# A change to a kernel

A Trainium2 kernel in raw Bass. Each change is traced through the code before it is run; then its result is given, and at the end why.

## The inputs

The reference program's inputs, by name, type and shape:

~~~text
x: float32 [16, 256, 128]
ctx_1024: float32 [16, 64, 128]
mask_BxSxS2_bf1: bool [16, 256, 64]
mask_BxS2_bf1: bool [16, 64]
L0_xattn_Wq: float32 [128, 128]
L0_xattn_Wkv: float32 [128, 256]
L0_xattn_Wo: float32 [128, 128]
L0_ffn_w_gate: float32 [384, 128]
L0_ffn_w_up: float32 [384, 128]
L0_ffn_w_down: float32 [128, 384]
L1_xattn_Wq: float32 [128, 128]
L1_xattn_bq: float32 [128]
L1_xattn_Wk: float32 [128, 128]
L1_xattn_bk: float32 [128]
L1_xattn_Wv: float32 [128, 128]
L1_xattn_bv: float32 [128]
L1_xattn_Wo: float32 [128, 128]
L1_xattn_bo: float32 [128]
L1_ffn_expert_sel: float32 [16, 128]
L1_ffn_keys: float32 [16, 128, 32]
L1_ffn_values: float32 [16, 32, 128]
L1_ffn_route_scale: float32 [1]
L2_xattn_Wq: float32 [128, 128]
L2_xattn_bq: float32 [128]
L2_xattn_Wkv: float32 [128, 256]
L2_xattn_bkv: float32 [256]
L2_xattn_Wo: float32 [128, 128]
L2_xattn_bo: float32 [128]
L2_ffn_Wg: float32 [128, 512]
L2_ffn_bg: float32 [512]
L2_ffn_Wu: float32 [128, 512]
L2_ffn_bu: float32 [512]
L2_ffn_Wd: float32 [512, 128]
L2_ffn_bd: float32 [128]
L2_ffn_Wq: float32 [128, 512]
L2_ffn_keys: float32 [4, 64, 2, 64]
L2_ffn_down_embed: float32 [512, 128]
L2_ffn_up_embed: float32 [512, 128]
L3_xattn_wq_w: float32 [128, 128]
L3_xattn_wk_w: float32 [128, 128]
L3_xattn_wv_w: float32 [128, 128]
L3_xattn_dense_w: float32 [128, 128]
L3_xattn_wq_b: float32 [128]
L3_xattn_wk_b: float32 [128]
L3_xattn_wv_b: float32 [128]
L3_xattn_dense_b: float32 [128]
L3_ffn_gate_w: float32 [8, 128]
L3_ffn_gate_bias: float32 [8]
L3_ffn_w1: float32 [8, 128, 128]
L3_ffn_w3: float32 [8, 128, 128]
L3_ffn_w2: float32 [8, 128, 128]
L3_ffn_sw1: float32 [256, 128]
L3_ffn_sw3: float32 [256, 128]
L3_ffn_sw2: float32 [128, 256]
~~~

## The kernel

This version passes the check below. Parts that the changes do not touch are left out, as marked.

~~~python
from contextlib import ExitStack
import concourse.bass as bass
import numpy as np
from concourse import mybir
F32 = mybir.dt.float32
BF16 = mybir.dt.bfloat16
U8 = mybir.dt.uint8
I16 = mybir.dt.int16
U16 = mybir.dt.uint16
U32 = mybir.dt.uint32
I32 = mybir.dt.int32
ALU = mybir.AluOpType
ACT = mybir.ActivationFunctionType
AX = mybir.AxisListType
ds = bass.ds
P = 128
B, SQ, SK, D = 16, 256, 64, 128
N_TILES = B * SQ // P
N_GROUPS = N_TILES // 4
# ... lines 20 to 34 left out
E3 = 8
TOPK3 = 2
PAIRS3 = E3 * (E3 - 1) // 2
NB3 = (B * SQ + PAIRS3 * (P - 1)) // P
ROW3 = 2 * P + 4
XS3, G3, ID3 = P, 2 * P, 2 * P + 2
PACKS = {
    "const": [("ident", P), ("kmask32", 4), ("umask", 2), ("kmask64", 2), ("vmask8", 64), ("vmask64", P),
# ... lines 43 to 52 left out
    "f3": [("f3_gate", E3), ("f3_w", E3 * 3 * P), ("f3_s1", 2 * P), ("f3_s3", 2 * P),
           ("f3_s2", 2 * P), ("f3_tri", P), ("f3_exp", E3), ("f3_pair", PAIRS3), ("f3_blk", 60), ("f3_lohi", 1),
           ("f3_tri28", PAIRS3)],
# ... lines 56 to 60 left out
def build(nc, dram):
    with ExitStack() as ctx:
# ... lines 63 to 65 left out
        def S(name):
            if name not in sems:
                sems[name] = ctx.enter_context(nc.semaphore(name))
            return sems[name]
        X = sb("X", [P, N_TILES, D])
        stats = sb("stats", [P, N_TILES, 6])
        W = {}
# ... lines 73 to 87 left out
        ident = W["ident"]
# ... lines 89 to 95 left out
        gbias3 = sb("gbias3", [P, E3])
# ... lines 97 to 106 left out
            def take(self, n, dt=F32):
                words = n if dt == F32 else (n + 1) // 2
                piece = big[:, self.at:self.at + words]
                self.at += words
                assert self.at <= self.limit
                return piece if dt == F32 else piece.bitcast(dt)[:, 0:n]
        psum = ctx.enter_context(nc.psum_tensor("psum", [P, 8, 512], F32))
        def bank(i):
            return psum[:, i, :]
# ... lines 116 to 151 left out
        def settle(eng):
            eng.sem_inc(S("settled"), 1)
        def link(eng, chain, counter):
            def step(ins):
                counter[0] += 1
                ins.then_inc(chain, 1)
                eng.wait_ge(chain, counter[0])
# ... lines 159 to 162 left out
        def ln_var_dve(dve, s, k=0):
# ... lines 164 to 170 left out
            dve.tensor_tensor(diff, me, mo, ALU.subtract).then_inc(ln, 1)
# ... lines 172 to 198 left out
        def late_var_dve(dve):
# ... lines 200 to 205 left out
            dve.tensor_tensor(late_diff, late_stats[:, :, 1], stats[:, lo:hi, 4], ALU.subtract).then_inc(ln, 1)
            dve.tensor_tensor(diff, late_stats[:, :, 1], stats[:, lo:hi, 4], ALU.subtract).then_inc(c, 1)
# ... lines 208 to 248 left out
        def normalise_act(act, s, g, j, k=0):
# ... lines 250 to 252 left out
            for t in range(GT):
                ins = act.activation(hrow[:, j, t * P:(t + 1) * P], tile_of(X, 4 * g + t), ACT.Identity,
                                     scale=rstd[:, ds(4 * g + t, 1)], bias=shifted[:, ds(4 * g + t, 1)])
            ins.then_inc(sem(s, "normed"), 1)
        def normalise(dve, s, g, j):
            dve.wait_ge(sem(s, "turned"), at(s, "turned") + g + 1)
            for t in range(GT):
                ins = dve.tensor_scalar(hrow[:, j, t * P:(t + 1) * P], tile_of(X, 4 * g + t),
                                        mean[:, ds(4 * g + t, 1)], rstd[:, ds(4 * g + t, 1)],
                                        ALU.subtract, ALU.mult)
            ins.then_inc(sem(s, "normed"), 1)
        def turn(pe, s, g, j, bank_free=None):
# ... lines 265 to 267 left out
            for t in range(GT):
                ins = pe.transpose(bank(0)[:, t * P:(t + 1) * P], hrow[:, j, t * P:(t + 1) * P], ident)
# ... lines 270 to 273 left out
        def residual(dve, s, g, src, last_sub, ready):
# ... lines 275 to 277 left out
            xg = X[:, ds(4 * g, 4), :]
            dve.tensor_tensor(xg, xg, src.rearrange("p (t n) -> p t n", t=GT), ALU.add).then_inc(sem(s, "res"), 1)
            tail_stats(dve, s, g, last_sub)
        def tail_stats(dve, s, g, last_sub):
            if not last_sub:
                dve.wait_ge(sem(s, "res"), at(s, "res") + g + 1 + 1)
                for t in range(GT):
                    late = s == "a2" and 4 * g >= EARLY
                    dve.bn_stats(late_stats[:, 4 * g + t - EARLY, :] if late else tile_of(stats, 4 * g + t),
                                 tile_of(X, 4 * g + t)).then_inc(sem(s, "bn"), 1)
                for i, op in enumerate((ALU.max, ALU.min) if s == "a0" else ()):
                    dve.tensor_reduce(ext[:, i, ds(4 * g, GT)], X[:, ds(4 * g, GT), :], AX.X, op)\
                        .then_inc(S("f0_ext"), 1)
        def stats_done(dve, s, nxt, k=0):
            dve.wait_ge(sem(s, "bn"), at(s, "bn") + ln_parts(nxt)[k][1])
            dve.sem_inc(sem(nxt, "stats"), 1)
        def bias_rows(pool, s):
            row = addrow[:, HAS_ROW[s], :]
            pool.wait_ge(S("rows"), 1)
            with pool.Fori(0, N_GROUPS) as g:
                pool.wait_ge(sem(s, "normed"), at(s, "normed") + g + 1)
                xg = X[:, ds(4 * g, 4), :]
                pool.tensor_tensor(xg, xg, row.unsqueeze(1).to_broadcast([P, GT, P]), ALU.add)\
# ... lines 301 to 359 left out
        def heads_pool(pool, L):
# ... lines 361 to 365 left out
            def rows(g):
                pool.wait_ge(sem(s, "normed"), at(s, "normed") + g + 1)
                xg = X[:, ds(4 * g, 4), :]
                pool.tensor_tensor(xg, xg, row.unsqueeze(1).to_broadcast([P, GT, P]), ALU.add)\
                    .then_inc(sem(s, "biased"), 1)
            def weights(b):
# ... lines 372 to 374 left out
                pool.tensor_tensor(
                    L.vw[b % 2].rearrange("p (q e n) -> p q e n", q=4, e=2),
                    L.V2[b // 4][:, b % 4, :].rearrange("p (q n) -> p q n", q=4).unsqueeze(2).to_broadcast([P, 4, 2, 32]),
                    W["vmask8"].rearrange("p (e n) -> p e n", e=2).unsqueeze(1).to_broadcast([P, 4, 2, 32]),
# ... lines 379 to 410 left out
        def heads_pe_ops(pe, L):
# ... lines 412 to 439 left out
            def MX(b, t):
# ... lines 441 to 451 left out
                for u in range(2):
                    rows = slice(64 * u, 64 * u + 64)
                    ins = pe.matmul(bank(1 + 2 * t + u), L.q16[b % 2][rows, t * P:(t + 1) * P],
                                    L.kbd16[rows, b].rearrange("p u n -> p (u n)"), start=True, stop=not L.keys)
                for u in range(2) if L.keys else ():
                    rows = slice(64 * u, 64 * u + 64)
                    ins = pe.matmul(bank(1 + 2 * t + u).rearrange("p (h k) -> p h k", k=SK), row64[rows, :],
                                    L.km16[rows, b * SK:(b + 1) * SK].unsqueeze(1).to_broadcast([64, 8, SK]),
                                    start=False, stop=True)
                ins.then_inc(hs("mx_ps"), 1)
            def NM(b):
# ... lines 463 to 465 left out
                for t in range(2):
                    ins = pe.transpose(bank(5)[:, t * P:(t + 1) * P], L.nm[b % 2][:, t * P:(t + 1) * P], ident)
                ins.then_inc(hs("nm_ps"), 1)
            def ST(b):
# ... lines 470 to 474 left out
                for e in range(2):
                    for r in range(4):
                        rows = slice(32 * r, 32 * r + 32)
                        pe.matmul(bank(1 + r)[:, 256 * e:256 * e + 256], L.kbd[rows, b, e * P:(e + 1) * P],
                                  L.qT[b % L.ahead][rows, :], start=True, stop=False)
                    for r in range(4):
                        rows = slice(32 * r, 32 * r + 32)
# ... lines 482 to 484 left out
            def PV(b, which):
                if which == 0:
# ... lines 487 to 492 left out
                for e in range(2):
                    for r in range(4):
                        w = W["vmask8"][:, 32 * e:32 * e + 32] if which else \
                            L.vw[b % 2][:, 64 * r + 32 * e:64 * r + 32 * e + 32]
                        ins = pe.matmul(bank(6)[32 * r:32 * r + 32, 256 * which:256 * which + 256], w,
                                        L.pt[b % 2][:, (2 * r + e) * 256:(2 * r + e + 1) * 256],
                                        start=(e == 0), stop=(e == 1))
                if which:
# ... lines 501 to 550 left out
        def heads_act_ops(act, L):
# ... lines 552 to 595 left out
            def exp(b, half):
                act.wait_ge(hs("st_ps"), hat(s, "st_ps") + b + 1)
                if half == 0 and b >= 2:
                    act.wait_ge(hs("pv"), hat(s, "pv") + b - 1)
                act.activation(L.pt[b % 2][:, 1024 * half:1024 * half + 1024],
                               psum[:, 1 + 2 * half:3 + 2 * half, :].rearrange("p c n -> p (c n)"), ACT.Exp,
                               bias=L.kmT[:, b:b + 1] if L.keys else 0.0, scale=L.scale).then_inc(hs("pt"), 1)
            def norm_half(b):
# ... lines 604 to 610 left out
                for t in (2, 3) if hf else (0, 1):
                    ins = act.activation(hrow[:, g % 2, t * P:(t + 1) * P], tile_of(X, 4 * g + t), ACT.Identity,
# ... lines 613 to 656 left out
        def heads_dve_ops(dve, L):
# ... lines 658 to 666 left out
            def keys_cos(i, src):
                dve.wait_ge(hs("k_ps"), hat(s, "k_ps") + 2 * i + 1)
                step(dve.scalar_tensor_tensor(
                    out=v(L.t1), in0=v(bank(src)), scalar=col(s + "_bk"),
                    in1=W["cosk"].unsqueeze(1).to_broadcast([P, 8, SK]), op0=ALU.add, op1=ALU.mult))
            def keys_sin(i, src):
                dve.wait_ge(hs("k_ps"), hat(s, "k_ps") + 2 * i + 2)
                step(dve.scalar_tensor_tensor(
                    out=v(L.t2), in0=v(bank(src)), scalar=col(s + "_bks"),
                    in1=W["sink"].unsqueeze(1).to_broadcast([P, 8, SK]), op0=ALU.add, op1=ALU.mult))
# ... lines 677 to 685 left out
            def masks():
                dve.wait_ge(S("ld_kmask"), 32)
                dve.tensor_scalar(L.km16, kmrow_u8[:, :], 1.0, MASKED, ALU.subtract, ALU.mult).then_inc(hs("mask"), 1)
                dve.tensor_scalar(L.kmT, kmT_u8[:, :], 1.0, MASKED, ALU.subtract, ALU.mult).then_inc(hs("mask"), 1)
            def mx(b, t):
# ... lines 691 to 696 left out
                dve.tensor_reduce(nm, psum[:, 1 + 2 * t:3 + 2 * t, :].rearrange("p c (r l k) -> p (c r) l k", r=2, k=SK),
                                  AX.X, ALU.max, negate=True).then_inc(hs("mx"), 1)
# ... lines 699 to 752 left out
        def att0_pe(pe):
            s = "a0"
            pe.sem_inc(sem(s, "turned"), 2)
# ... lines 756 to 808 left out
            def TO(g):
# ... lines 810 to 814 left out
                for t in range(GT):
                    ins = pe.transpose(bank(4)[:, t * P:(t + 1) * P], ow0[g % 2][:, t * P:(t + 1) * P], ident)
# ... lines 817 to 907 left out
        def att0_dve(dve, nxt):
            s = "a0"
            dve.sem_inc(sem(s, "res"), 1)
# ... lines 911 to 913 left out
            def mx(g):
# ... lines 915 to 917 left out
                dve.tensor_reduce(nm0[g % 2], bank(2).rearrange("p (h k) -> p h k", k=SK), AX.X, ALU.max,
                                  negate=True).then_inc(hs("mx"), 1)
            def over(g):
# ... lines 921 to 927 left out
                dve.tensor_tensor(ow0[g % 2].rearrange("p (c t n) -> p c t n", c=2, t=4), both[:, :, :, 0:64],
                                  rz.unsqueeze(3).to_broadcast([P, 2, 4, 64]), ALU.mult).then_inc(hs("ow"), 1)
            def add(g):
                dve.wait_ge(hs("o_ps"), g + 1)
                xg = X[:, 4 * g:4 * g + 4, :]
                dve.tensor_tensor(xg, xg, bank(7).rearrange("p (t n) -> p t n", t=GT), ALU.add)\
                    .then_inc(sem(s, "res"), 1)
            def first_stats(lo, hi):
                for t in range(lo, hi):
                    dve.bn_stats(stats[:, t, :], X[:, t, :]).then_inc(S("bn0"), 1)
# ... lines 938 to 948 left out
            dve.sem_inc(sem(s, "stats"), 1)
# ... lines 950 to 963 left out
            dve.sem_inc(S("f0_go"), 1)
        def att0_pool(pool):
# ... lines 966 to 971 left out
            pool.tensor_copy(vw0[:, :, :, 64], W["kmask64"].unsqueeze(1).to_broadcast([P, B, 2])).then_inc(hs("ones"), 1)
            pool.wait_ge(S("ld_mask"), 16)
            for c in range(4):
                for h in range(2):
                    pool.tensor_scalar(m16[:, 8 * c:8 * c + 8, h * SK:(h + 1) * SK],
                                       mask_u8[:, 8 * c * SK:8 * (c + 1) * SK].rearrange("p (t k) -> p t k", k=SK),
                                       1.0, MASKED, ALU.subtract, ALU.mult).then_inc(hs("mask"), 1)
            def less_max(g):
# ... lines 980 to 984 left out
                pool.tensor_tensor(mm16[g % 2].rearrange("p (h k) -> p h k", k=SK),
                                   m16[:, 4 * g:4 * g + 4, :].rearrange("p t (h k) -> p (t h) k", k=SK),
                                   nm0[g % 2].unsqueeze(2).to_broadcast([P, 8, SK]), ALU.add).then_inc(hs("kv"), 1)
            def norm(g):
# ... lines 989 to 991 left out
                for t in range(GT):
                    ins = pool.tensor_scalar(hrow[:, g % 2, t * P:(t + 1) * P], X[:, 4 * g + t, :],
                                             mean[:, 4 * g + t:4 * g + t + 1], rstd[:, 4 * g + t:4 * g + t + 1],
                                             ALU.subtract, ALU.mult)
# ... lines 996 to 1003 left out
        def f0_weights_dve(dve, part):
# ... lines 1005 to 1010 left out
            step(dve.tensor_reduce(sc, w, AX.X, ALU.max, apply_absolute_value=True))
# ... lines 1012 to 1014 left out
            dve.tensor_tensor(lev, w, inv.unsqueeze(2).to_broadcast([P, 12, QBLOCK]), ALU.mult).then_inc(S("f0_wl"), 1)
            dve.wait_ge(S("f0_wl"), part + 1)
            dve.tensor_tensor(w, lev, sc.unsqueeze(2).to_broadcast([P, 12, QBLOCK]), ALU.mult).then_inc(S("f0_wp"), 1)
        def f0_weights_pe(pe):
            for i, n in enumerate(("gate", "up", "down")):
                pe.wait_ge(S("f0_wp"), i + 1)
                for c in range(NC0):
                    ins = pe.transpose(bank(1 + i)[:, c * P:(c + 1) * P], W["f0_" + n][:, c * P:(c + 1) * P], ident)
# ... lines 1023 to 1027 left out
        def scale_of(dve, which, n, c, step):
            for i in range(n):
                w = which + i
                step(dve.tensor_reduce(qs[:, 16 + w:17 + w], amax[:, w, :], AX.X, ALU.max))
            dve.sem_inc(S("f0_pmax"), 1)
        def scale_finish(dve, which, n, k, step):
            dve.wait_ge(S("f0_gmax"), k)
            for i in range(n):
                w = which + i
# ... lines 1037 to 1060 left out
        def f0_dve(dve, a1):
# ... lines 1062 to 1064 left out
            def absmax(i, A, g):
                dve.tensor_reduce(amax[:, i, g:g + 1], A[:, g, :], AX.X, ALU.max,
                                  apply_absolute_value=True).then_inc(S("f0_am"), 1)
            dve.wait_ge(S("f0_ext"), 2 * N_GROUPS)
            bc = lambda a: a.unsqueeze(1).to_broadcast([P, 2, N_TILES])
            step(dve.tensor_tensor(normext, ext, bc(mean), ALU.subtract))
            step(dve.tensor_tensor(normext, normext, bc(rstd), ALU.mult))
            step(dve.tensor_reduce(qs[:, 16:17], normext.rearrange("p i t -> p (i t)"), AX.X, ALU.max,
                                   apply_absolute_value=True))
            dve.sem_inc(S("f0_pmax"), 1)
            scale_finish(dve, 0, 1, 1, step)
            step(dve.tensor_scalar(rlevel, rstd, inv(0), None, ALU.mult))
            def token_levels(g):
                for t in range(GT):
                    ins = dve.tensor_scalar(xq[g % 2][:, t * P:(t + 1) * P], X[:, 4 * g + t, :],
                                            mean[:, 4 * g + t:4 * g + t + 1], rlevel[:, 4 * g + t:4 * g + t + 1],
                                            ALU.subtract, ALU.mult)
# ... lines 1082 to 1103 left out
            dve.sem_inc(S("f0_next"), 1)
# ... lines 1105 to 1128 left out
            dve.sem_inc(S("f0_next"), 1)
# ... lines 1130 to 1151 left out
            dve.sem_inc(S("f0_next"), 1)
# ... lines 1153 to 1306 left out
        def f1_gates(dve, g, j):
# ... lines 1308 to 1318 left out
            dve.tensor_reduce(f1s[:, 0, :], top1[:, :, 0:MOE1_K], AX.X, ALU.add).then_inc(S("f1_g"), 1)
            dve.tensor_tensor(ga, pr, top1[:, :, MOE1_K - 1:MOE1_K].to_broadcast([P, GT, MOE1_E]), ALU.is_ge)\
# ... lines 1321 to 1327 left out
            dve.scalar_tensor_tensor(out=ga, in0=ga, scalar=rscale[:, 0:1],
                                     in1=f1s[:, 1, :].unsqueeze(2).to_broadcast([P, GT, MOE1_E]),
                                     op0=ALU.mult, op1=ALU.mult).then_inc(S("f1_g"), 1)
            dve.wait_ge(S("f1_g"), 8 * g + 8)
        def f1_pe(pe, a2):
# ... lines 1333 to 1335 left out
            def body(g, j, last):
# ... lines 1337 to 1342 left out
                def tr(t):
                    pe.wait_ge(S("f1_hid"), 4 * g + t + 1 + 2)
                    pe.wait_ge(S("f1_hidT"), 4 * g + t + 1)
                    for c in range(4):
                        ins = pe.transpose(bank(4 + t % 2)[:, c * P:(c + 1) * P], hid1[t % 2][:, c * P:(c + 1) * P],
                                           ident)
# ... lines 1349 to 1405 left out
        def f1_act(act, a2):
            act.sem_inc(S("f1_hidT"), 2)
# ... lines 1408 to 1443 left out
        def f1_dve(dve, a2):
            s = "f1"
            dve.sem_inc(S("f1_hid"), 2)
            ga = gate1.rearrange("p (t e) -> p t e", t=GT)
            def hidden(g, t):
# ... lines 1449 to 1451 left out
                dve.scalar_tensor_tensor(out=hid1[t % 2].rearrange("p (e h) -> p e h", h=MOE1_H),
                                         in0=bank(2 + t % 2).rearrange("p (e h) -> p e h", h=MOE1_H), scalar=0.0,
                                         in1=ga[:, t, :].unsqueeze(2).to_broadcast([P, MOE1_E, MOE1_H]),
# ... lines 1455 to 1514 left out
        sl = [f2.take(512) for _ in range(2)]
# ... lines 1516 to 1534 left out
        def f2_top(dve, G, t):
# ... lines 1536 to 1543 left out
            dve.tensor_tensor(pair2[:, t].rearrange("p h (a b) -> p h a b", a=8),
                              top2x[:, t, :, :].unsqueeze(3).to_broadcast([P, NH2, 8, 8]),
                              top2y[:, t, :, :].unsqueeze(2).to_broadcast([P, NH2, 8, 8]), ALU.add)\
# ... lines 1547 to 1552 left out
        def f2_less_best(dve, G):
            dve.wait_ge(S("f2_t3"), 16 * G + 16)
            dve.tensor_tensor(e8, lead2, pair2[:, :, :, 0:1].to_broadcast([P, GT, NH2, 8]), ALU.subtract)\
# ... lines 1556 to 1568 left out
        def f2_first_act(act):
            act.sem_inc(S("f2_sim"), 2)
# ... lines 1571 to 1599 left out
        def f2_pe(pe, a3):
# ... lines 1601 to 1620 left out
            def body(g, j, one_more, two_more):
# ... lines 1622 to 1646 left out
                def turn_weights(t):
                    pe.wait_ge(S("f2_tt"), 2 * g + 2)
                    for c in range(4):
                        if t in WHOLE:
                            ins = pe.transpose(bank(6 - 2 * (t % 2))[:, c * P:(c + 1) * P],
                                               ew[t][:, c * P:(c + 1) * P], ident)
                        for n in range(NFOLD) if t not in WHOLE else ():
                            ins = pe.matmul(bank(6 - 2 * (t % 2))[:, c * P:(c + 1) * P],
                                            ew[t][:, n * 512 + c * P:n * 512 + (c + 1) * P], ident,
# ... lines 1656 to 1688 left out
        def f2_act(act, a3):
            s = "f2"
            act.sem_inc(S("f2_sl"), 1)
            act.sem_inc(S("f2_sg"), 1)
# ... lines 1693 to 1717 left out
            def norm(g, j):
                act.wait_ge(sem(s, "turned"), at(s, "turned") + g + 1)
                for t in range(GT):
                    ins = act.activation(hrow[:, j, t * P:(t + 1) * P], tile_of(X, 4 * g + t), ACT.Identity,
# ... lines 1722 to 1733 left out
            def body(g, j, one_more, two_more):
                act.wait_ge(S("f2_pwT"), 4 * g + 1)
                for c in range(4):
# ... lines 1737 to 1739 left out
                    act.activation(sl[c % 2], bank(3), ACT.Silu, bias=col("f2_bg%d" % c)).then_inc(S("f2_sl"), 1)
# ... lines 1741 to 1770 left out
        def f2_pool(pool):
            s = "f2"
            row = addrow[:, HAS_ROW[s], :]
            def pairs(G, t, before=None):
# ... lines 1775 to 1778 left out
                for h in range(NH2):
                    ins = pool.tensor_tensor(
                        ssum[t][:, h * 512:(h + 1) * 512].rearrange("p (i j) -> p i j", i=ROWS2),
                        st[:, 0, h, 0:ROWS2].unsqueeze(2).to_broadcast([P, ROWS2, NK2]),
                        st[:, 1, h, :].unsqueeze(1).to_broadcast([P, ROWS2, NK2]), ALU.add)
# ... lines 1784 to 1793 left out
            def bias(g):
                pool.wait_ge(sem(s, "normed"), at(s, "normed") + g + 1)
                xg = X[:, ds(4 * g, 4), :]
                pool.tensor_tensor(xg, xg, row.unsqueeze(1).to_broadcast([P, GT, P]), ALU.add)\
# ... lines 1798 to 1818 left out
        def f2_dve(dve, a3):
            s = "f2"
            dve.sem_inc(S("f2_aT"), 1)
            dve.sem_inc(S("f2_pwT"), 1)
# ... lines 1823 to 1826 left out
            def z(G):
                dve.wait_ge(S("f2_e8"), G + 1)
                dve.tensor_reduce(z2.rearrange("p (t h) -> p t h", t=GT), e8, AX.X, ALU.add).then_inc(S("f2_z"), 1)
            def shift(G):
                dve.wait_ge(S("f2_lnz"), G + 1)
                dve.scalar_tensor_tensor(out=shift2.rearrange("p (t h) -> p t h", t=GT), in0=lead2[:, :, :, 0],
                                         scalar=-1.0, in1=lnz2.rearrange("p (t h) -> p t h", t=GT),
                                         op0=ALU.mult, op1=ALU.subtract).then_inc(S("f2_shift"), 1)
            def weigh(G, t):
                if t == 0:
                    dve.wait_ge(S("f2_b2"), G + 1)
                for h in range(NH2):
                    dve.wait_ge(S("f2_ew"), 16 * G + 4 * t + h + 1)
                    blk = slice(h * 512, (h + 1) * 512)
# ... lines 1841 to 1844 left out
            def total(G):
                dve.wait_ge(S("f2_mw"), 16 * G + 16)
                dve.tensor_reduce(tot2, tots2, AX.X, ALU.add).then_inc(S("f2_tt"), 1)
# ... lines 1848 to 1860 left out
            def body(g, j, one_more, two_more):
# ... lines 1862 to 1867 left out
                for c in range(4):
# ... lines 1869 to 1871 left out
                    dve.scalar_tensor_tensor(out=aT[:, c, :], in0=bank(4 + 2 * (c % 2)),
                                             scalar=col("f2_bu%d" % c), in1=sl[c % 2],
# ... lines 1874 to 1888 left out
                        ln_var_dve(dve, "a3", 0)
                else:
                    normalise(dve, "a3", 0, 0)
                    a3.keys16(0)
                    normalise(dve, "a3", 1, 1)
                for t in range(GT):
                    dve.wait_ge(S("f2_tr"), 4 * g + t + 1)
                    dve.wait_ge(S("f2_sg"), 4 * g + 4 + 1)
                    if t >= 2:
                        dve.wait_ge(S("f2_o_ps"), 4 * g + t - 1)
                    dve.tensor_tensor(pwT[t % 2].rearrange("p (c n) -> p c n", c=4),
                                      bank(6 - 2 * (t % 2)).rearrange("p (c n) -> p c n", c=4),
                                      sgT[:, :, t * P:(t + 1) * P], ALU.mult).then_inc(S("f2_pwT"), 1)
                    if one_more:
                        weigh(g + 1, t)
                if not one_more:
                    a3.keys16(1)
                residual(dve, s, g, bank(7), False, (S("f2_o_ps"), 4 * g + 4))
            groups2(dve, body)
            stats_done(dve, s, "a3", 1)
            ln_var_dve(dve, "a3", 1)
            for b in range(2):
                a3.mx(b, 0)
                a3.mx(b, 1)
        rowbuf = big[:, 2 * HALF - N_TILES * ROW3 - 512:2 * HALF - 512].rearrange("p (t n) -> p t n", n=ROW3)
        f3 = Carve(2 * HALF - N_TILES * ROW3 - 512)
        hT3 = [hT[:, 0, :], hT[:, 1, :]] + [f3.take(GN) for _ in range(N_GROUPS - 2)]
        sil3 = [f3.take(GN) for _ in range(2)]
        up3 = [f3.take(GN) for _ in range(2)]
        hid3 = [f3.take(GN) for _ in range(4)]
# ... lines 1919 to 1926 stand in the diff
        D3 = f3.take(N_TILES * PAIRS3).rearrange("p (t k) -> p t k", k=PAIRS3)
        pre3 = [f3.take(16 + N_TILES + 1) for _ in range(2)]
        base3 = f3.take(N_TILES)
        nb3, st3, en3, st128 = (f3.take(2) for _ in range(4))
        nb3i = f3.take(2).bitcast(I32)
        ge3, oh3 = f3.take(60), f3.take(60)
        tri16 = f3.take(P, BF16)
        ones16 = f3.take(2, BF16)
        ones28 = f3.take(P)
        tab3 = f3.take(32).bitcast(I32)
        word3 = f3.take(32)
        RS = 12
        slots = Carve(7 * GN)
        slot3 = [slots.take(ROW3) for _ in range(RS)]
        hTb = [f3.take(P) for _ in range(3)]
        silb = [f3.take(2 * P) for _ in range(2)]
        hidb = [f3.take(2 * P) for _ in range(2)]
        hidTb = [f3.take(2 * P) for _ in range(2)]
        out3 = [f3.take(P) for _ in range(RS)]
        POOLED = 3
        SIL3 = 4 * POOLED + 2 * (N_GROUPS - POOLED)
        def sil_count(g, e):
            return 4 * g + 2 * e + 2 if g < POOLED else 2 * POOLED + 2 * g + e + 1
        ON_ACT, ON_POOL, ON_DVE = (1, 2, 7), (3, 4, 5), (0, 6)
        def f3_normed(pe, g):
            for name, groups in (("f3_nA", ON_ACT), ("f3_nP", ON_POOL), ("f3_nD", ON_DVE)):
                if g in groups:
                    pe.wait_ge(S(name), groups.index(g) + 1)
        def f3_ln_ready(eng, g):
            eng.wait_ge(sem("f3", "ln"), at("f3", "ln") + LN_STEPS * (1 + int(4 * g >= EARLY)))
        def f3_norm_dve(dve, g):
            for t in range(4 * g, 4 * g + 4):
                ins = dve.tensor_scalar(rowbuf[:, t, 0:P], X[:, t, :], mean[:, t:t + 1], rstd[:, t:t + 1],
                                        ALU.subtract, ALU.mult)
            ins.then_inc(S("f3_nD"), 1)
        def f3_norm_act(act, g):
            f3_ln_ready(act, g)
            for t in range(4 * g, 4 * g + 4):
                ins = act.activation(rowbuf[:, t, 0:P], X[:, t, :], ACT.Identity, scale=rstd[:, t:t + 1],
                                     bias=shifted[:, t:t + 1])
            ins.then_inc(S("f3_nA"), 1)
        def f3_turn(pe, g, free=None):
# ... lines 1969 to 1973 left out
            for t in range(GT):
                ins = pe.transpose(bank(g % 2)[:, t * P:(t + 1) * P], rowbuf[:, 4 * g + t, 0:P], ident)
# ... lines 1976 to 1979 left out
        def f3_logits(pe, g):
            pe.wait_ge(S("f3_hT"), g + 1)
            if g == 0:
                pe.wait_ge(S("ld_f3"), 16)
            for t in range(GT):
                c = 4 * g + t
                ins = pe.matmul(bank(5)[:, c * E3:(c + 1) * E3], hT3[g][:, t * P:(t + 1) * P], W["f3_gate"],
                                start=True, stop=True)
            ins.then_inc(S("f3_lg"), 1)
        ahead_f3 = Ahead("f3")
        ahead_f3.turn0 = lambda pe, free: f3_turn(pe, 0, free)
        ahead_f3.logits0 = lambda pe: f3_logits(pe, 0)
        ahead_f3.norm0 = lambda dve: f3_norm_dve(dve, 0)
        ahead_f3.gates0 = lambda dve: None
        def f3_first_act(act):
            f3_norm_act(act, 1)
            f3_take(act, 0)
        ahead_f3.first_act = f3_first_act
        def f3_pool(pool):
            pool.wait_ge(S("f2_tr"), 4 * N_GROUPS)
            pool.iota(rowbuf[:, :, ID3].bitcast(U32), [[P, N_TILES]], base=0, channel_multiplier=1)\
                .then_inc(S("f3_pad"), 1)
            for g in ON_POOL:
                f3_ln_ready(pool, g)
                for t in range(4 * g, 4 * g + 4):
                    ins = pool.tensor_scalar(rowbuf[:, t, 0:P], X[:, t, :], mean[:, t:t + 1], rstd[:, t:t + 1],
                                             ALU.subtract, ALU.mult)
                ins.then_inc(S("f3_nP"), 1)
            for g in range(POOLED):
                for e in range(2):
                    pool.wait_ge(S("f3_sil"), sil_count(g, e))
# ... lines 2011 to 2020 stand in the diff
                                        rowbuf[:, t, :], None).then_inc(S("f3_sent"), 16)
            pool.drain()
            for j in range(NB3):
                if j == NB3 // 2:
                    pool.drain()
                pool.wait_ge(S("f3_x"), N_GROUPS + j + 1)
                if j >= 4:
                    pool.wait_ge(S("b_so%d" % (j % 4)), 16 * (j // 4))
                pool.indirect_dma_start(dram["out"], bass.IndirectOffsetOnAxis(slot3[j % RS][:, ID3:ID3 + 1].bitcast(U32), 0),
                                        out3[j % RS], None, bounds_check=B * SQ - 1, oob_is_err=False)\
                    .then_inc(S("b_so%d" % (j % 4)), 16)
            for r in range(4):
                pool.wait_ge(S("b_so%d" % r), 16 * ((NB3 - 1 - r) // 4 + 1))
        def f3_sp(sp):
            sp.wait_ge(S("f3_sent"), 16 * N_TILES)
            for j in range(NB3):
                if j >= RS:
                    sp.wait_ge(S("b_so%d" % (j % 4)), 16 * (j // 4 - 2))
                if j >= 4:
                    sp.wait_ge(S("b_in%d" % (j % 4)), 16 * (j // 4))
                sp.dma_start(slot3[j % RS], dram["rows3"][j * P:(j + 1) * P, :]).then_inc(S("b_in%d" % (j % 4)), 16)
        def f3_pe(pe):
            def up(g, e):
                pe.wait_ge(S("f3_hT"), g + 1)
                if 0 < g <= POOLED:
                    pe.wait_ge(S("f3_sil"), sil_count(g - 1, e))
                elif g:
                    pe.wait_ge(S("f3_hid"), 2 * g - 1 + e)
                pe.matmul(bank(2 + e), W["f3_s1"][:, e * P:(e + 1) * P], hT3[g], start=True, stop=True)\
                    .then_inc(S("f3_up"), 1)
                pe.matmul(bank(4 + 3 * e), W["f3_s3"][:, e * P:(e + 1) * P], hT3[g], start=True, stop=True)\
                    .then_inc(S("f3_up"), 1)
            def down(g):
                pe.wait_ge(S("f3_hid"), 2 * g + 2)
                if g >= 2:
                    pe.wait_ge(S("f3_x"), g - 1)
                for t in range(GT):
                    for e in range(2):
                        ins = pe.matmul(bank(g % 2)[:, t * P:(t + 1) * P], hid3[2 * (g % 2) + e][:, t * P:(t + 1) * P],
                                        W["f3_s2"][:, e * P:(e + 1) * P], start=(e == 0), stop=(e == 1))
                ins.then_inc(S("f3_y"), 1)
            def counts():
                pe.wait_ge(S("f3_m"), 1)
                for t in range(N_TILES):
                    ins = pe.matmul(bank(6)[0:PAIRS3, 448 + t:449 + t], M3[:, t, :], ones16[:, 0:1], start=True, stop=True)
                ins.then_inc(S("f3_lg"), 1)
            def firsts():
                pe.wait_ge(S("f3_m"), 2)
# ... lines 2069 to 2084 stand in the diff
            pe.wait_ge(sem("a3", "res"), at("a3", "res") + N_GROUPS + 1)
            up(0, 1)
            f3_logits(pe, 1)
            for g in range(3, N_GROUPS):
                f3_turn(pe, g)
                f3_logits(pe, g - 1)
            f3_logits(pe, N_GROUPS - 1)
            pe.wait_ge(S("f3_hT"), N_GROUPS)
# ... lines 2093 to 2105 stand in the diff
                up(g, 0)
# ... lines 2107 to 2114 stand in the diff
                w = words[j // 2]
                w = w << 7 - 5 * field if field < 2 else w >> 5 * field - 7
                return (w & 31 * P).with_bounds(min_val=0, max_val=(E3 - 1) * 3 * P)
            for i in range(NB3 + 3):
                if i < NB3 and i % 2 == 0:
                    m = i // 2
                    _, (words[m],) = nc.values_load_multi_w_load_instructions(
                        tab3[0:1, m:m + 1], engines=[mybir.EngineType.PE], min_val=0, max_val=2 ** 20 - 1,
                        skip_runtime_bounds_check_because="the table holds experts' offsets alone")
                if i < NB3:
                    j = i
                    pe.wait_ge(S("b_in%d" % (j % 4)), 16 * (j // 4 + 1))
                    pe.transpose(bank(j % 2)[:, 0:P], slot3[j % RS][:, 0:P], ident).then_inc(S("f3_tn"), 1)
                if 1 <= i <= NB3:
                    j = i - 1
                    pe.wait_ge(S("f3_hT"), N_GROUPS + j + 1)
                    for k in range(2):
                        ins = pe.matmul(bank(2 + j % 2)[:, 2 * P * k:2 * P * (k + 1)], hTb[j % 3],
                                        W["f3_w"][:, ds(weights_at(j, k), 2 * P)], start=True, stop=True)
                    ins.then_inc(S("b_u"), 1)
                if 2 <= i <= NB3 + 1:
                    j = i - 2
                    pe.wait_ge(S("f3_hid"), 2 * N_GROUPS + 2 * j + 2)
                    for k in range(2):
                        ins = pe.transpose(bank(4 + 3 * (j % 2))[:, k * P:(k + 1) * P], hidb[j % 2][:, k * P:(k + 1) * P],
                                           ident)
                    ins.then_inc(S("b_th"), 1)
                if i >= 3:
                    j = i - 3
                    pe.wait_ge(S("b_hidT"), j + 1)
# ... lines 2145 to 2175 left out
                        act.wait_ge(S("b_u"), i - 2)
                    act.activation(hTb[i % 3], bank(i % 2)[:, 0:P], ACT.Copy).then_inc(S("f3_hT"), 1)
                if 1 <= i <= NB3:
                    j = i - 1
                    act.wait_ge(S("b_u"), j + 1)
                    if j >= 2:
                        act.wait_ge(S("f3_hid"), 2 * N_GROUPS + 2 * j - 2)
                    act.activation(silb[j % 2].rearrange("p (k n) -> p k n", k=2),
                                   bank(2 + j % 2).rearrange("p (k n) -> p k n", k=2)[:, :, 0:P], ACT.Silu)\
                        .then_inc(S("f3_sil"), 1)
                if i >= 2:
                    j = i - 2
                    act.wait_ge(S("b_th"), j + 1)
                    if j >= 2:
                        act.wait_ge(S("f3_y"), N_GROUPS + j - 1)
                    act.activation(hidTb[j % 2], bank(4 + 3 * (j % 2))[:, 0:2 * P], ACT.Copy).then_inc(S("b_hidT"), 1)
        def f3_dve(dve):
            c = [0]
            step = link(dve, S("f3_c"), c)
            def gates():
                lo, hi = 0, N_TILES
                n = hi - lo
                sl = slice(lo, hi)
                bc = lambda a: a.unsqueeze(2).to_broadcast([P, n, E3])
                logits = bank(5)[:, 0:n * E3].rearrange("p (t e) -> p t e", e=E3)
                dve.wait_ge(S("f3_lg"), N_GROUPS)
                step(dve.tensor_reduce(mx3[:, sl], logits, AX.X, ALU.max))
                dve.tensor_tensor(prob3[:, sl, :], logits, bc(mx3[:, sl]), ALU.subtract).then_inc(S("f3_less"), 1)
                dve.wait_ge(S("f3_ex"), 1)
# ... lines 2205 to 2227 stand in the diff
                bc = lambda a: a.unsqueeze(2).to_broadcast([P, N_TILES, E3])
                step(dve.tensor_tensor(eq3[i], bc(a), W["f3_exp"].unsqueeze(1).to_broadcast([P, N_TILES, E3]),
                                       ALU.is_equal))
                step(dve.tensor_tensor(eq3[i], eq3[i], prob3, ALU.mult))
                step(dve.tensor_reduce(rowbuf[:, :, G3 + i], eq3[i], AX.X, ALU.add))
            def hid(g, e):
                dve.wait_ge(S("f3_sil"), sil_count(g, e))
                dve.wait_ge(S("f3_up"), 4 * g + 2 * e + 2)
                if g >= 2:
                    dve.wait_ge(S("f3_y"), g - 1)
                dve.tensor_tensor(hid3[2 * (g % 2) + e], sil3[e], bank(4 + 3 * e), ALU.mult).then_inc(S("f3_hid"), 1)
            def add(g):
                dve.wait_ge(S("f3_y"), g + 1)
                dve.tensor_tensor(rowbuf[:, 4 * g:4 * g + 4, XS3:XS3 + P], X[:, 4 * g:4 * g + 4, :],
                                  bank(g % 2).rearrange("p (t n) -> p t n", t=GT), ALU.add).then_inc(S("f3_x"), 1)
            ln_rstd_dve(dve, "f3", 1)
            f3_norm_dve(dve, 6)
            step(dve.tensor_copy(tri16, W["f3_tri"]))
            step(dve.memset(ones16, 1.0))
            step(dve.memset(ones28, 1.0))
# ... lines 2248 to 2253 stand in the diff
            for i, d in enumerate((1, 2, 4, 8, 16)):
                a, b = pre3[i % 2], pre3[1 - i % 2]
                step(dve.tensor_tensor(b[K, 16:17 + N_TILES], a[K, 16:17 + N_TILES], a[K, 16 - d:17 + N_TILES - d], ALU.add))
            pre = pre3[1]
            step(dve.tensor_scalar(nb3i[K, 0:1], pre[K, 16 + N_TILES:17 + N_TILES], 1.0 / P, 0.498, ALU.mult, ALU.add))
            dve.tensor_copy(nb3[K, 0:1], nb3i[K, 0:1]).then_inc(S("f3_m"), 1)
            dve.wait_ge(S("f3_lg"), N_GROUPS + 2)
            step(dve.tensor_copy(st3[K, 0:1], bank(6)[K, 480:481]))
            step(dve.tensor_scalar(st128[K, 0:1], st3[K, 0:1], float(P), None, ALU.mult))
            step(dve.tensor_scalar(base3[K, :], pre[K, 16:16 + N_TILES], st128[K, 0:1], None, ALU.add))
            dve.tensor_tensor(D3[K, :, :], base3[K, :].unsqueeze(2).to_broadcast([PAIRS3, N_TILES, PAIRS3]),
                              ident[K, 0:PAIRS3].unsqueeze(1).to_broadcast([PAIRS3, N_TILES, PAIRS3]), ALU.mult)\
                .then_inc(S("f3_m"), 1)
            dve.wait_ge(S("f3_m"), 2)
            step(dve.tensor_tensor(en3[K, 0:1], st3[K, 0:1], nb3[K, 0:1], ALU.add))
# ... lines 2269 to 2283 stand in the diff
                                     scalar=1024.0, in1=word3[0:1, 0:30], op0=ALU.mult, op1=ALU.add)\
                .then_inc(S("f3_m"), 1)
            dve.wait_ge(S("f3_hid"), 2 * POOLED)
            hid(3, 0)
            hid(3, 1)
            add(2)
            for g in range(4, N_GROUPS):
                hid(g, 0)
                hid(g, 1)
                add(g - 1)
            add(N_GROUPS - 1)
            for i in range(1, NB3 + 3):
                if i <= NB3:
                    j = i - 1
                    dve.wait_ge(S("b_in%d" % (j % 4)), 16 * (j // 4 + 1))
                    dve.wait_ge(S("f3_sil"), SIL3 + j + 1)
                    if j >= 2:
                        dve.wait_ge(S("b_th"), j - 1)
                    for k in range(2):
                        dve.scalar_tensor_tensor(out=hidb[j % 2][:, k * P:(k + 1) * P],
                                                 in0=bank(2 + j % 2)[:, (2 * k + 1) * P:(2 * k + 2) * P],
                                                 scalar=slot3[j % RS][:, G3 + k:G3 + k + 1],
                                                 in1=silb[j % 2][:, k * P:(k + 1) * P],
                                                 op0=ALU.mult, op1=ALU.mult).then_inc(S("f3_hid"), 1)
                if i >= 3:
                    j = i - 3
                    dve.wait_ge(S("f3_y"), N_GROUPS + j + 1)
                    if j >= RS:
                        dve.wait_ge(S("b_so%d" % (j % 4)), 16 * (j // 4 - 2))
# ... lines 2313 to 2315 left out
        def setup_dve(dve):
# ... lines 2317 to 2319 left out
            dve.tensor_copy(ident16[:, :], ident).then_inc(S("cst"), 1)
            dve.wait_ge(S("ld_x"), 16)
            for t in range(LN0):
                dve.bn_stats(stats[:, t, :], X[:, t, :]).then_inc(S("bn0"), 1)
            dve.wait_ge(S("bn0"), LN0)
            dve.sem_inc(sem("a0", "stats"), 1)
        def rows_dve(dve):
            dve.wait_ge(S("ld_rows"), 48)
            dve.wait_ge(S("ld_once"), 16)
            for i in range(3):
                dve.tensor_scalar(bvmat[:, i, :], ident, 0.0, col("a%d_bv" % (i + 1)), ALU.mult, ALU.add)\
                    .then_inc(S("bvm"), 1)
        def rows_finish_dve(dve):
# ... lines 2333 to 2341 left out
            dve.sem_inc(S("rows"), 1)
            dve.sem_inc(S("f2_simw"), 1)
# ... lines 2344 to 2357 left out
        def _(sp):
            x_in = dram["x"].rearrange("(t p) d -> p t d", p=P)
            sp.dma_start(X[:, 0:LN0, :], x_in[:, 0:LN0, :]).then_inc(S("ld_x"), 16)
# ... lines 2361 to 2364 left out
            sp.dma_start(X[:, LN0:N_TILES, :], x_in[:, LN0:N_TILES, :]).then_inc(S("ld_x"), 16)
            sp.dma_start(kmrow_u8[:, :], dram["kmrow"].to_broadcast([P, B * SK])).then_inc(S("ld_kmask"), 16)
            sp.dma_start(kmT_u8[:, :], dram["kmT"]).then_inc(S("ld_kmask"), 16)
            sp.dma_start(pack_sb["f0"][:, :], dram["pack_f0"]).then_inc(S("ld_f0"), 16)
            sp.dma_start(rows_bc[:, :], dram["rows"].to_broadcast([P, 4 * P])).then_inc(S("ld_rows"), 16)
            sp.dma_start(gbias3[:, :], dram["gbias"].to_broadcast([P, E3])).then_inc(S("ld_rows"), 16)
            sp.dma_start(rscale[:, :], dram["rscale"].to_broadcast([P, 1])).then_inc(S("ld_rows"), 16)
# ... lines 2372 to 2377 left out
            sp.dma_start(dram["rows3"].rearrange("(b p) n -> p b n", p=P),
                         pad3[:, :].unsqueeze(1).to_broadcast([P, NB3, ROW3])).then_inc(S("ld_rows"), 16)
# ... lines 2380 to 2432 left out
def constants():
    p = np.arange(P)
    c = {"ident": np.eye(P)}
# ... lines 2436 to 2443 left out
    lohi = [(a, b) for a in range(E3) for b in range(a + 1, E3)]
    every = lambda a: np.broadcast_to(np.asarray(a)[None, :], (P, len(a)))
    c["f3_tri"] = p[:, None] < p[None, :]
    c["f3_exp"], c["f3_pair"], c["f3_blk"] = every(E3 - np.arange(E3)), every(np.arange(PAIRS3) - 27), every(np.arange(60))
    c["f3_lohi"] = np.concatenate([3 * np.asarray(lohi) @ [[1], [32]], np.zeros((P - PAIRS3, 1))], 0)
    c["f3_tri28"] = c["f3_tri"][:, 0:PAIRS3]
# ... lines 2450 to 2456 left out
def layout(i):
# ... lines 2458 to 2475 left out
    half = lambda a: np.concatenate([a, a], 0)
    w["f2_wqT"] = half(i["L2_ffn_Wq"].reshape(D, 8, 64).transpose(2, 1, 0).reshape(64, -1))
    w["f2_keysT"] = half(i["L2_ffn_keys"].transpose(3, 2, 0, 1).reshape(64, -1))
# ... lines 2479 to 2485 left out
    w["f3_s1"], w["f3_s3"] = i["L3_ffn_sw1"].T, i["L3_ffn_sw3"].T
# ... lines 2487 to 2527 left out
~~~

## The check

Each version is built for the chip and then run in the instruction-level simulator with its race detector on. The run must end, and the outputs must be finite and agree with the reference within bounds. A version can fail by a data race, a semaphore race, a deadlock, NaN or inf, wrong values, a read of memory that it has not written, or a refusal by the build. The simulator fills memory that was never written with NaN and refuses most reads of bytes that still belong to an earlier tile. The race detector takes semaphore waits and drains, with what follows from them, as order. Queue order serves between TensorE's matmuls and transposes, except in the row-tile case below; on another engine it does not order a compute instruction's write after an earlier compute instruction's read, whatever the distance. It also counts as data races, when nothing orders them, two engines on one PSUM bank and 32-partition quadrant, reads included; two matmuls from different row tiles of one tiling mode into one bank and quadrant; and two Pool instructions in which different Q7 cores both read or both write the same 16 partitions, the cores being counted from each operand's start partition. A wait on an engine's compute instruction covers its earlier compute instructions. Most reads of SBUF or PSUM bytes last written under another tensor's name are refused, padding included.

## Change 1, to the kernel above

~~~diff
--- before.py
+++ after.py
@@ -1919,8 +1919,7 @@
         prob3 = f3.take(N_TILES * E3).rearrange("p (t e) -> p t e", e=E3)
         bias3 = f3.take(N_TILES * E3).rearrange("p (t e) -> p t e", e=E3)
         eq3 = [f3.take(N_TILES * E3).rearrange("p (t e) -> p t e", e=E3) for _ in range(2)]
-        which3 = [f3.take(N_TILES) for _ in range(2)]
-        mx3, sum3, rec3, lo3, hi3, pid3, place3f = (f3.take(N_TILES) for _ in range(7))
+        mx3, second3, sum3, rec3, lo3, hi3, place3f = (f3.take(N_TILES) for _ in range(7))
         place3 = f3.take(N_TILES).bitcast(U32)
         M3 = f3.take(N_TILES * PAIRS3, BF16).rearrange("p (t k) -> p t k", k=PAIRS3)
         pm3 = [f3.take(16 * PAIRS3).rearrange("p (t k) -> p t k", k=PAIRS3) for _ in range(2)]
@@ -2011,10 +2010,11 @@
                     if g >= 2:
                         pool.wait_ge(S("f3_y"), g - 1)
                     pool.tensor_tensor(hid3[2 * (g % 2) + e], sil3[e], up3[e], ALU.mult).then_inc(S("f3_hid"), 1)
-            pool.wait_ge(S("f3_m"), 5)
             pool.wait_ge(S("ld_rows"), 64)
             pool.wait_ge(S("f3_pad"), 3)
             for t in range(N_TILES):
+                if t % 16 == 0:
+                    pool.wait_ge(S("f3_m"), 5 + t // 16)
                 if t % GT == 0:
                     pool.wait_ge(S("f3_x"), t // GT + 1)
                 pool.indirect_dma_start(dram["rows3"], bass.IndirectOffsetOnAxis(place3[:, t:t + 1], 0),
@@ -2069,16 +2069,19 @@
                 pe.matmul(bank(6)[0:PAIRS3, 480:481], W["f3_tri28"][0:PAIRS3, :], nb3[0:PAIRS3, 0:1],
                           start=True, stop=True).then_inc(S("f3_lg"), 1)
             def places():
-                pe.wait_ge(S("f3_m"), 4)
-                pe.matmul(bank(6)[0:1, 448:508], W["f3_lohi"][0:PAIRS3, :], oh3[0:PAIRS3, :], start=True, stop=True)
                 for h in range(2):
+                    if h:
+                        pe.wait_ge(S("f3_m"), 4)
+                        pe.matmul(bank(6)[0:1, 448:508], W["f3_lohi"][0:PAIRS3, :], oh3[0:PAIRS3, :], start=True, stop=True)
+                    else:
+                        pe.wait_ge(S("f3_m"), 3)
                     pe.matmul(bank(5 + h)[:, 0:16 * PAIRS3], tri16,
                               M3[:, 16 * h:16 * h + 16, :].rearrange("p t k -> p (t k)"), start=True, stop=False,
                               skip_group_check=True)
                     ins = pe.matmul(bank(5 + h)[:, 0:16 * PAIRS3], ones28[0:PAIRS3, :],
                                     D3[0:PAIRS3, 16 * h:16 * h + 16, :].rearrange("p t k -> p (t k)"),
                                     start=False, stop=True, skip_group_check=True)
-                ins.then_inc(S("f3_lg"), 1)
+                    ins.then_inc(S("f3_lg"), 1)
             up(0, 0)
             f3_turn(pe, 1)
             f3_turn(pe, 2)
@@ -2093,13 +2096,13 @@
             up(1, 0)
             up(1, 1)
             down(0)
+            counts()
             up(2, 0)
+            firsts()
             up(2, 1)
-            counts()
+            places()
             down(1)
-            firsts()
             up(3, 0)
-            places()
             up(3, 1)
             down(2)
             for g in range(4, N_GROUPS):
@@ -2107,8 +2110,11 @@
                 up(g, 1)
                 down(g - 1)
             down(N_GROUPS - 1)
-            pe.wait_ge(S("f3_m"), 6)
+            pe.wait_ge(S("f3_m"), 7)
             pe.wait_ge(S("f3_x"), N_GROUPS)
+            pe.wait_ge(S("f3_sent"), 16 * (N_TILES - 4))
+            for _ in range(8):
+                pe.matmul(bank(3)[:, 0:2 * P], ident, W["f3_s1"], start=True, stop=True)
             words = {}
             def weights_at(j, k):
                 field = 2 * (j % 2) + k
@@ -2205,23 +2211,25 @@
                 step(dve.tensor_reduce(sum3[:, sl], prob3[:, sl, :], AX.X, ALU.add))
                 step(dve.reciprocal(rec3[:, sl], sum3[:, sl]))
                 step(dve.tensor_tensor(prob3[:, sl, :], prob3[:, sl, :], bc(rec3[:, sl]), ALU.mult))
+                eqp = bank(5)[:, 256:512].rearrange("p (t e) -> p t e", e=E3)
+                mxp, firstp, pidp = (bank(5)[:, 32 * i:32 * i + 32] for i in range(3))
                 step(dve.tensor_tensor(bias3[:, sl, :], prob3[:, sl, :], gbias3[:, :].unsqueeze(1).to_broadcast([P, n, E3]),
                                        ALU.add))
                 rev = W["f3_exp"].unsqueeze(1).to_broadcast([P, n, E3])
                 def largest(which):
-                    step(dve.tensor_reduce(mx3, bias3, AX.X, ALU.max))
-                    step(dve.tensor_tensor(eq3[0], bias3, bc(mx3), ALU.is_equal))
-                    step(dve.tensor_tensor(eq3[0], eq3[0], rev, ALU.mult))
-                    step(dve.tensor_reduce(which, eq3[0], AX.X, ALU.max))
-                largest(which3[0])
-                step(dve.tensor_tensor(eq3[0], rev, bc(which3[0]), ALU.is_equal))
-                step(dve.scalar_tensor_tensor(out=bias3, in0=eq3[0], scalar=-3e38, in1=bias3, op0=ALU.mult, op1=ALU.add))
-                largest(which3[1])
-                step(dve.tensor_tensor(lo3, which3[0], which3[1], ALU.max))
-                step(dve.tensor_tensor(hi3, which3[0], which3[1], ALU.min))
-                step(dve.scalar_tensor_tensor(out=pid3, in0=lo3, scalar=-3.0, in1=lo3, op0=ALU.add, op1=ALU.mult))
-                step(dve.scalar_tensor_tensor(out=pid3, in0=pid3, scalar=-0.5, in1=hi3, op0=ALU.mult, op1=ALU.subtract))
-                dve.tensor_tensor(M3[:, sl, :], pid3[:, sl].unsqueeze(2).to_broadcast([P, n, PAIRS3]),
+                    step(dve.tensor_reduce(mxp, bias3, AX.X, ALU.max))
+                    step(dve.tensor_tensor(eqp, bias3, bc(mxp), ALU.is_equal))
+                    step(dve.tensor_tensor(eqp, eqp, rev, ALU.mult))
+                    step(dve.tensor_reduce(which, eqp, AX.X, ALU.max))
+                largest(firstp)
+                step(dve.tensor_tensor(eqp, rev, bc(firstp), ALU.is_equal))
+                step(dve.scalar_tensor_tensor(out=bias3, in0=eqp, scalar=-3e38, in1=bias3, op0=ALU.mult, op1=ALU.add))
+                largest(second3)
+                step(dve.tensor_tensor(lo3, firstp, second3, ALU.max))
+                step(dve.tensor_tensor(hi3, firstp, second3, ALU.min))
+                step(dve.scalar_tensor_tensor(out=pidp, in0=lo3, scalar=-3.0, in1=lo3, op0=ALU.add, op1=ALU.mult))
+                step(dve.scalar_tensor_tensor(out=pidp, in0=pidp, scalar=-0.5, in1=hi3, op0=ALU.mult, op1=ALU.subtract))
+                dve.tensor_tensor(M3[:, sl, :], pidp.unsqueeze(2).to_broadcast([P, n, PAIRS3]),
                                   W["f3_pair"].unsqueeze(1).to_broadcast([P, n, PAIRS3]), ALU.is_equal)\
                     .then_inc(S("f3_m"), 1)
             def gate_column(i, a):
@@ -2248,6 +2256,7 @@
             for a in pre3:
                 step(dve.memset(a[0:PAIRS3, 0:17], 0.0))
             gates()
+            gate_column(0, lo3)
             K = slice(0, PAIRS3)
             dve.wait_ge(S("f3_lg"), N_GROUPS + 1)
             step(dve.tensor_copy(pre3[0][K, 17:17 + N_TILES], bank(6)[K, 448:448 + N_TILES]))
@@ -2269,15 +2278,15 @@
             step(dve.tensor_scalar(ge3[K, :], W["f3_blk"][K, :], st3[K, 0:1], None, ALU.is_ge))
             dve.scalar_tensor_tensor(out=oh3[K, :], in0=W["f3_blk"][K, :], scalar=en3[K, 0:1], in1=ge3[K, :],
                                      op0=ALU.is_lt, op1=ALU.mult).then_inc(S("f3_m"), 1)
-            gate_column(0, lo3)
+            add(0)
             gate_column(1, hi3)
-            add(0)
-            dve.wait_ge(S("f3_lg"), N_GROUPS + 3)
             for h in range(2):
-                step(dve.tensor_tensor(pm3[h], M3[:, 16 * h:16 * h + 16, :],
+                half = slice(16 * h, 16 * h + 16)
+                dve.wait_ge(S("f3_lg"), N_GROUPS + 3 + h)
+                step(dve.tensor_tensor(pm3[h], M3[:, half, :],
                                        bank(5 + h)[:, 0:16 * PAIRS3].rearrange("p (t k) -> p t k", k=PAIRS3), ALU.mult))
-                step(dve.tensor_reduce(place3f[:, 16 * h:16 * h + 16], pm3[h], AX.X, ALU.add))
-            dve.tensor_copy(place3, place3f).then_inc(S("f3_m"), 1)
+                step(dve.tensor_reduce(place3f[:, half], pm3[h], AX.X, ALU.add))
+                dve.tensor_copy(place3[:, half], place3f[:, half]).then_inc(S("f3_m"), 1)
             add(1)
             step(dve.tensor_copy(word3[0:1, 0:30], bank(6)[0:1, 448:508].rearrange("p (b k) -> p b k", k=2)[:, :, 0]))
             dve.scalar_tensor_tensor(out=tab3[0:1, 0:30], in0=bank(6)[0:1, 448:508].rearrange("p (b k) -> p b k", k=2)[:, :, 1],
~~~

### Trace

1. Hunks in order.
 - Carve: `which3` and `pid3` go, `second3` comes. Seven `N_TILES` pieces replace nine, so space shrinks by 64 words.
 - `f3_pool`: the single `f3_m` wait for 5 becomes `5 + t // 16` at t = 0 and t = 16.
 - `places()`: half 0 waits `f3_m` 3 and writes bank 5. Half 1 waits 4, writes the table in bank 6 and then its half. Each half increments `f3_lg`.
 - PE order: `counts`, `firsts` and `places` move earlier among the `up` and `down` calls.
 - PE before the block loop: `f3_m` 7, a new `f3_sent` wait for `16 * (N_TILES - 4)`, and eight matmuls into bank 3.
 - `gates()`: `eqp`, `mxp`, `firstp` and `pidp` live in bank 5.
 - `gate_column(0, lo3)` moves to just after `gates()`. `add(0)` goes before `gate_column(1, hi3)`.
 - Place computation: one wait and one `f3_m` increment per half.

2. Is the new PSUM scratch legal and correctly sized? `eqp` is columns 256:512, 32 × 8 = 256 elements. `mxp`, `firstp` and `pidp` are 0:32, 32:64 and 64:96. All are fp32, so writes are whole words.
 The Trainium skill's PSUM page allows a VectorE instruction one tensor input from PSUM. The input pairs are bias3/mxp, eqp/rev, rev/firstp, eqp/bias3, firstp/second3, lo3/lo3, pidp/hi3 and pidp/f3_pair. Each has at most one from PSUM.

3. Do those writes destroy logits still needed? The last printed logits reader is the subtraction into `prob3`, which increments `f3_less`. `dve.wait_ge(S("f3_ex"), 1)` follows it, and ACT's exponent needs that subtraction. The first write of bank 5 by DVE comes after several `step` calls. `eqp` occupies columns 256:512, apart from the logits at 0:256. `mxp` is rewritten in the second `largest` after `step` has waited on its reader. Ordered.

4. Does PE touch bank 5 meanwhile? `f3_lg` ≥ 8 means all logits are written. PE then runs up(1,0) and up(1,1) in banks 2, 4, 3, 7, and down(0) in bank 0. `counts` waits `f3_m` 1, the M3 instruction that reads `pidp` last, and writes bank 6. Half 0 of `places` writes bank 5 after `f3_m` 3, later still. No collision is visible.

5. `f3_m` by hand: M3 gives 1, `nb3` 2, `D3` 3, `oh3` 4, place half 0 gives 5, half 1 gives 6, `tab3` 7. Pool waits 5 for t = 0 and 6 for t = 16, and reads `place3[:, t:t+1]` from the finished half. PE waits 7. `f3_lg`: logits 8, counts 9, firsts 10, halves 11 and 12. DVE waits `N_GROUPS + 3 + h` = 11 and 12. All agree.

6. Operands of half 0: `tri16` and `ones28` are stepped before `gates()`, M3 is covered by 1 and D3 by 3. `oh3` is used only with h = 1, behind 4. Bank 6 was read by DVE at columns 448:480 and 480:481, before `f3_m` 3. When half 1 writes bank 6, DVE can be reading only bank 5 or bank 0. The table at 448:508 is in row 0; the following `start=True` matmul clears bits but not data, and nothing accumulates on the table afterwards. It survives.

7. Could the PE reorder deadlock? `counts` stands before up(2,0) and needs M3, hence `f3_ex`. Through up(1,1), PE needs `sil_count(0, e)`; down(0) needs `f3_hid` 2, given by Pool. If ACT queued its exponent behind group 2's Silu there would be a cycle; ACT's lines are left out, so this is not decided here.
 The rest: DVE waits 9 from counts, 10 from firsts, then `add(0)` waits `f3_y` 1 from down(0), already ahead of counts in PE order. It then waits 11. PE between firsts and places has up(2,1), which needs `sil_count(1, 1)`. Half 1 needs `f3_m` 4, which DVE gives without half 0. `add(1)` needs down(1), which follows `places`. down(2) needs `f3_x` 1 and `f3_hid` 6; Pool's group 2 needs `f3_y` 1 and, for its Silus, `f3_sil` 12. up(4,0) needs `f3_hid` 7 from hid(3,0). These finish.

8. The moved gate column: `gate_column(0, lo3)` uses `eq3[0]`, no longer used by `gates()`, plus `prob3` and `lo3`, all stepped. Both columns of `rowbuf` are written before `f3_m` 5, so Pool's scatter at t = 0 sees them. Its XS3 part is behind `f3_x` 1, and t = 4 is behind `f3_x` 2.

9. The warm-up matmuls write bank 3 columns 0:256. Earlier contents came from up(7,1), read by ACT's Silu; `f3_x` 8 implies `add(7)`, down(7), hid(7,1) and so that Silu. The operands `ident` and `f3_s1` are loaded. The next writer of bank 3 is PE. The data side is clean.

10. What does `pe.wait_ge(S("f3_sent"), 16 * (N_TILES - 4))` wait for? The value is 16 × 28 = 448. Pool issues 32 scatters, each `.then_inc(S("f3_sent"), 16)`, total 512. Trips: t = 0 waits `f3_m` 5 and `f3_x` 1 and issues; t = 1, 2, 3 issue with no wait; t = 16 waits `f3_m` 6 and `f3_x` 5; t = 28 waits `f3_x` 8; t = 29 to 31 issue straight after. None waits on `f3_sent`.
 So when PE's wait is met, the scatters t = 28 to 31 may be in flight alongside t = 27 and earlier. 448 can be made of t = 0 to 27, or of some increments of 28 to 31 with an earlier one outstanding.

11. Does some order make it unique? The Trainium skill's DMA page says DMAs are not ordered even on one engine and queue, that each takes its 16 increments from engines finishing independently, and that a wait over two in-flight DMAs sharing a semaphore can be filled by the later one. PE's preceding `f3_x` 8 orders the adds and what came before them, not the scatters. The `pool.drain()` stands after the loop, after all 32 issues. SP's older wait uses the full 512, which only one set of increments can meet. The block loop uses the careful form: `b_in` and `b_so` are split four ways, and each reissue waits for the preceding count. Nothing similar guards 448. PE reads nothing the scatters write, so values do not suffer, but the wait itself is satisfiable by different increments, which the check names as a semaphore race.

12. Weighing: the scratch in bank 5, the split halves and both counters close. The open item is ACT's unseen order, only a possible deadlock. The partial wait at 448 of 512 is plain on the printed lines and holds on any schedule. The forecast is a semaphore race on `f3_sent`, reported at the PE wait.

Verdict before the run: it fails with a semaphore race (chance of passing: 14 in 100).

### Result

The version failed with a semaphore race.

~~~text
SemaphoreRace: PE (I-11376) waits for semaphore $117 f3_sent >= 448, which can be met by Pool (I-14520) (incremented it to 16), Pool (I-14523) (incremented it to 32), Pool (I-14526) (incremented it to 48), Pool (I-14529) (incremented it to 64), Pool (I-14533) (incremented it to 80), Pool (I-14536) (incremented it to 96), Pool (I-14539) (incremented it to 112), Pool (I-14542) (incremented it to 128), Pool (I-14546) (incremented it to 144), Pool (I-14549) (incremented it to 160), Pool (I-14552) (incremented it to 176), Pool (I-14555) (incremented it to 192), Pool (I-14559) (incremented it to 208), Pool (I-14562) (incremented it to 224), Pool (I-14565) (incremented it to 240), Pool (I-14568) (incremented it to 256), Pool (I-14573) (incremented it to 272), Pool (I-14576) (incremented it to 288), Pool (I-14579) (incremented it to 304), Pool (I-14582) (incremented it to 320), Pool (I-14586) (i
~~~

## Trying a fix

Steps 10 and 11 found it: PE I-11376 is the added `f3_sent` wait for 448, and the Pool entries, cut after 320, are scatter increments towards 512. The last four scatters need their own semaphore, so that 448 is a full count; SP must await both.

~~~diff
--- before.py
+++ after.py
@@ -2019,5 +2019,6 @@
                     pool.wait_ge(S("f3_x"), t // GT + 1)
                 pool.indirect_dma_start(dram["rows3"], bass.IndirectOffsetOnAxis(place3[:, t:t + 1], 0),
-                                        rowbuf[:, t, :], None).then_inc(S("f3_sent"), 16)
+                                        rowbuf[:, t, :], None)\
+                    .then_inc(S("f3_sent" if t < N_TILES - 4 else "f3_last"), 16)
             pool.drain()
             for j in range(NB3):
@@ -2033,5 +2034,6 @@
                 pool.wait_ge(S("b_so%d" % r), 16 * ((NB3 - 1 - r) // 4 + 1))
         def f3_sp(sp):
-            sp.wait_ge(S("f3_sent"), 16 * N_TILES)
+            sp.wait_ge(S("f3_sent"), 16 * (N_TILES - 4))
+            sp.wait_ge(S("f3_last"), 16 * 4)
             for j in range(NB3):
                 if j >= RS:
~~~

Scatters 0 to 27 now give `f3_sent` exactly 448 and the last four give the new semaphore 64, so every wait takes the full count. SP still waits for all 32 before loading `rows3`. The patch costs one more semaphore. A left-out wait on `f3_sent` for 512 would deadlock, but none is printed. A fault behind PE's wait, or in ACT's left-out order, remains the larger risk. Chance of passing: 86 in 100.

The patched version passed the check.

The run confirms that splitting the count clears the race and that nothing behind the wait fails the check; the patched version was not run on a chip. The patch cures the fault. PE still waits until scatters 0 to 27 have landed, and SP for all 32. It gives up one semaphore and no overlap. Whether left-out lines wait on `f3_sent` for 512 could not be read from the page; the pass shows no deadlock. No other printed place needs the same mend.

## Why change 1 failed

The deciding rule is the check's semaphore-race rule: a wait must not be one that different increments can meet; for this wait, each increment that it does not count had to be ordered after the wait or after the increments that it counts. The last four scatters had neither order. Before the change the printed wait on `f3_sent` was SP's, for the full total, which leaves no increment uncounted.

By the code, a chip would not get wrong data from the failing version: the wait only paces PE, that is eight matmuls into bank 3 that read `ident` and `f3_s1` and what stands behind them, and SP waits for the full total before it reads `rows3`. Only their timing would vary (not run).

The trace in hindsight. Steps 10 and 11 decided it and hold. The recount agrees: `f3_m` runs to 7, `f3_lg` to 12, scatter t = 28 waits `f3_x` 8, and the space saved is 64 words.

Step 7 left a possible deadlock open because ACT's lines are left out. The patched version keeps the same PE order and finishes in the simulator, so that doubt is settled there. The same pass agrees with steps 2 to 6, 8 and 9 on the bank 5 scratch, the split halves and the bank 3 matmuls. Nothing about a chip follows from it.

To carry over. When a change adds a wait for part of the total of a semaphore, check that different increments cannot meet it: as a rule, that each increment that the wait does not count is ordered after the wait or after the increments that it counts. If one is not, give it such an order, wait for the full total, or put the increments that the wait is about on a semaphore of their own, and let whoever needed the old total wait for both.
